# Bilinear field-pair interactions over embeddings, followed by a three-layer perceptron

A Trainium2 kernel in raw Bass, and a series of changes to it. Each change is traced through the code, then its result is given.

The kernel walks the batch in chunks of 512 samples and follows one Python list, `steps`, from which the sync, scalar, vector and tensor queues take their work. Embeddings of the three hot groups come from one-hot matmuls against tables split into three bf16 parts, while the other seven groups are gathered by indirect DMA and transposed on the tensor engine. For every pair of field groups the tensor engine makes `t_ps` units, the vector engine multiplies them with `e_t` into `prod`, and reducing matmuls collect sums in `z_ps`, which the scalar engine copies into the ring `z_sb` for three dense layers. Before the steps begin, `z_sb` also serves as staging space: `tables_raw` and `tables_rest` are views of it. Counting semaphores order all of this, among them `table_copied`, `table_split`, `one_hot_made`, `looked_up`, `x_made`, `x_taken`, `mult_done` and `red_done`.

## The inputs

The reference program's inputs, by name, type and shape:

~~~text
dense_ctx: float32 [2048, 16]
ids: int32 [2048, 40]
tbl_0: float32 [12500, 32]
tbl_1: float32 [1000, 32]
tbl_2: float32 [12500, 32]
tbl_3: float32 [12500, 32]
tbl_4: float32 [12500, 32]
tbl_5: float32 [1000, 32]
tbl_6: float32 [1000, 32]
tbl_7: float32 [1250, 32]
tbl_8: float32 [12500, 32]
tbl_9: float32 [12500, 32]
tbl_10: float32 [125000, 32]
tbl_11: float32 [12500, 32]
tbl_12: float32 [125000, 32]
tbl_13: float32 [12500, 32]
tbl_14: float32 [12500, 32]
tbl_15: float32 [1250, 32]
tbl_16: float32 [125000, 32]
tbl_17: float32 [12500, 32]
tbl_18: float32 [1250, 32]
tbl_19: float32 [12500, 32]
tbl_20: float32 [12500, 32]
tbl_21: float32 [125000, 32]
tbl_22: float32 [1250, 32]
tbl_23: float32 [1250, 32]
tbl_24: float32 [125000, 32]
tbl_25: float32 [1250, 32]
tbl_26: float32 [1250, 32]
tbl_27: float32 [1000, 32]
tbl_28: float32 [125000, 32]
tbl_29: float32 [12500, 32]
tbl_30: float32 [1000, 32]
tbl_31: float32 [1250, 32]
tbl_32: float32 [1000, 32]
tbl_33: float32 [12500, 32]
tbl_34: float32 [1250, 32]
tbl_35: float32 [1250, 32]
tbl_36: float32 [12500, 32]
tbl_37: float32 [1250, 32]
tbl_38: float32 [1000, 32]
tbl_39: float32 [12500, 32]
W_top1: float32 [796, 512]
b_top1: float32 [512]
W_top2: float32 [512, 256]
b_top2: float32 [256]
W_top3: float32 [256, 1]
L0_rec_W: float32 [780, 32, 32]
~~~

## The kernel

This version passes the check below.

~~~python
from contextlib import ExitStack
import numpy as np
import concourse.bass as bass
from concourse import mybir
F32 = mybir.dt.float32
I32 = mybir.dt.int32
BF16 = mybir.dt.bfloat16
F16 = mybir.dt.float16
ALU = mybir.AluOpType
ACT = mybir.ActivationFunctionType
P = 128
FIELDS = 40
E = 32
PER = P // E
GROUPS = FIELDS // PER
NB = 512
TILES = NB // P
HOT_GROUPS = 3
GATHERED = list(range(HOT_GROUPS, GROUPS))
EARLY_TURNS = list(range(HOT_GROUPS, PER))
TABLE_PARTS = 3
HOT_SLOTS = 3
BURSTS = [(g, c) for c in range(GROUPS) for g in range(c + 1)]
BURST_UNITS = [1 if g == c else 2 for g, c in BURSTS]
BURST_START = [sum(BURST_UNITS[:n]) for n in range(len(BURSTS))]
UNITS = sum(BURST_UNITS)
T_SLOTS = 3
PROD_SLOTS = 6
BATCHES = UNITS // 2
Z_SLOTS = E // PER
Z_BANKS = -(-BATCHES // Z_SLOTS)
Z_RING = 12
E_RING = 14
ROW_SLOTS = 10
H1_TILES = 4
H2_TILES = 2
DENSE_AT = PER * (BATCHES - (Z_BANKS - 1) * Z_SLOTS)
DIAGONAL = [[(0, 1), (1, 2), (0, 3)], [(2, 0), (3, 1), (2, 3)]]
W_PIECES = [(0, 4), (4, 6), (6, 8), (8, 10)]
assert UNITS % 2 == 0
def block_of(g, c):
    return c * (c + 1) // 2 + g
def first_unit(k, b):
    return k * UNITS + BURST_START[b]
def last_unit_with(k, c):
    b = block_of(c, GROUPS - 1)
    return first_unit(k, b) + BURST_UNITS[b] - 1
def item(k, c):
    return k * GROUPS + c
def hot_pieces(k, h, blocks):
    return [("hot", k, h, n) for n in range(blocks[h])]
def layer1_pieces(k, m):
    return [("layer1", k, m, kb) for kb in range(Z_BANKS)]
def layer2_pieces(k, m):
    return [("layer2", k, m, j) for j in range(H1_TILES)]
def layer3_pieces(k):
    return [("layer3", k, j) for j in range(H2_TILES)]
def between(k, chunks, blocks):
    at = {}
    if k == 0:
        turns = {c: block_of(0, c) - 2 for c in range(HOT_GROUPS + 1, GROUPS)}
        for c, b in turns.items():
            at.setdefault(b, []).append(("turn", 0, c))
        for h, c in zip(range(HOT_GROUPS), range(GROUPS - 1 - HOT_GROUPS, GROUPS - 1)):
            begin, room = turns[c] + 1, turns[c + 1] - turns[c] - 1
            for n, piece in enumerate(hot_pieces(1, h, blocks)):
                at.setdefault(begin + n * room // blocks[h], []).append(piece)
        at.setdefault(len(BURSTS) - 4, []).extend(("turn", 1, c) for c in EARLY_TURNS)
        return at
    plan = [(layer1_pieces(k - 1, 0), 0, 6), ([("turn", k, 4), ("turn", k, 5)], 7, 7),
            (layer1_pieces(k - 1, 1), 7, 12), (layer1_pieces(k - 1, 2), 13, 18), ([("turn", k, 6)], 18, 18),
            (layer1_pieces(k - 1, 3), 19, 24), ([("turn", k, 7)], 25, 25), ("hot", 0, 25, 29),
            (layer2_pieces(k - 1, 0), 30, 32), ([("turn", k, 8)], 33, 33), (layer2_pieces(k - 1, 1), 33, 35),
            ("hot", 1, 36, 42), ([("turn", k, 9)], 42, 42), (layer3_pieces(k - 1), 43, 44), ("hot", 2, 45, 52),
            ([("turn", k + 1, c) for c in EARLY_TURNS], 53, 53)]
    for entry in plan:
        pieces, first, last = entry[0], *entry[-2:]
        if pieces == "hot":
            pieces = hot_pieces(k + 1, entry[1], blocks) if entry[1] < HOT_GROUPS else []
        if pieces and pieces[0][1] < chunks:
            for n, piece in enumerate(pieces):
                at.setdefault(first + n * (last + 1 - first) // len(pieces), []).append(piece)
    return at
LAST_BLOCK = {}
def steps_of(chunks, blocks):
    for h in range(HOT_GROUPS):
        LAST_BLOCK[h] = blocks[h] - 1
    steps = []
    for h in range(HOT_GROUPS):
        steps += hot_pieces(0, h, blocks)
    steps.append(("turn", 0, HOT_GROUPS))
    reduced = 0
    for k in range(chunks):
        pieces = between(k, chunks, blocks)
        for b in range(len(BURSTS)):
            steps.append(("gen", k, b))
            steps += pieces.get(b, [])
            while 2 * reduced + 1 < first_unit(k, b):
                steps.append(("red", reduced))
                reduced += 1
    while reduced < chunks * BATCHES:
        steps.append(("red", reduced))
        reduced += 1
    k = chunks - 1
    steps += [("layer1", k, m, kb) for kb in range(Z_BANKS) for m in range(H1_TILES)]
    steps += layer2_pieces(k, 0) + layer2_pieces(k, 1) + layer3_pieces(k)
    hots = [n for n, s in enumerate(steps) if s[0] == "hot"]
    out = [("one_hot", *steps[n][1:]) for n in hots[:HOT_SLOTS - 1]]
    ahead = {n: ("one_hot", *steps[later][1:]) for n, later in zip(hots, hots[HOT_SLOTS - 1:])}
    for n, step in enumerate(steps):
        out.append(step)
        if n in ahead:
            out.append(ahead[n])
    return out
def use_of(step):
    kind, k = step[:2]
    if kind == "turn":
        return ("e", k, step[2]), True, True
    if kind == "hot":
        return ("e", k, step[2]), step[3] == 0, step[3] == LAST_BLOCK[step[2]]
    if kind == "layer1":
        return ("h1", k, step[2]), step[3] == 0, step[3] == Z_BANKS - 1
    if kind == "layer2":
        return ("h2", k, step[2]), step[3] == 0, step[3] == H1_TILES - 1
    if kind == "layer3":
        return ("y", k, 0), step[2] == 0, step[2] == H2_TILES - 1
    return None, False, False
def tower_kernel(nc, idx_lay, tables, w_lay, w1_lay, b1, w2, b2, w3, dense_t, ident_in, select_in, hot_ids,
                 hot_tables, row_numbers, field_blocks, out):
    batch = dense_t.shape[1]
    chunks = batch // NB
    H1, H2 = w2.shape
    M1, M2 = H1 // P, H2 // P
    GATHER = 16 * PER * TILES
    blocks = [max(field_blocks[h]) for h in range(HOT_GROUPS)]
    block_at = [sum(blocks[:h]) for h in range(HOT_GROUPS)]
    all_blocks = sum(blocks)
    assert M1 == H1_TILES and M2 == H2_TILES
    steps = steps_of(chunks, blocks)
    uses = []
    for step in steps:
        use, _, ends = use_of(step)
        if ends:
            uses.append(use)
    use_no = {use: n for n, use in enumerate(uses)}
    one_hots = [step[1:] for step in steps if step[0] == "one_hot"]
    one_hot_no = {s: n for n, s in enumerate(one_hots)}
    looked_up_to = {s: sum(o[2] < blocks[o[1]] - 1 for o in one_hots[:n + 1]) for n, s in enumerate(one_hots)}
    in_tail = {("h1", chunks - 1, m): m for m in range(M1)} | {("h2", chunks - 1, m): M1 + m for m in range(M2)}
    items = [(k, c) for k in range(chunks) for c in GATHERED]
    item_no = {kc: n for n, kc in enumerate(items)}
    hot_ids_16 = nc.dram_tensor("hot_ids_16", [chunks, HOT_GROUPS * PER * NB], F16, kind="Internal").ap()
    out_v = out.rearrange("(k b) o -> k o b", b=NB)
    dense_v = dense_t.rearrange("d (k b) -> k d b", b=NB)
    dense_rows = dense_t.shape[0]
    with ExitStack() as ctx:
        def sb(name, shape, dt=F32):
            return ctx.enter_context(nc.sbuf_tensor(name, shape, dt))
        def ps(name, shape):
            return ctx.enter_context(nc.psum_tensor(name, shape, F32))
        def sem(name):
            return ctx.enter_context(nc.semaphore(name))
        w_sb = sb("w_sb", [P, len(BURSTS), P])
        e_t = sb("e_t", [P, E_RING, NB])
        rows = sb("rows", [P, ROW_SLOTS, TILES, P])
        prod = sb("prod", [P, PROD_SLOTS, 2, NB])
        z_sb = sb("z_sb", [P, Z_RING, NB])
        w1_sb = sb("w1_sb", [P, Z_BANKS, H1])
        w2_sb = sb("w2_sb", [P, M1, H2])
        w3_sb = sb("w3_sb", [P, M2])
        b1_sb = sb("b1_sb", [P, M1])
        b2_sb = sb("b2_sb", [P, M2])
        h1_sb = sb("h1_sb", [P, M1, NB])
        h2_sb = sb("h2_sb", [P, M2, NB])
        y_sb = sb("y_sb", [1, NB])
        idx = sb("idx", [P, batch // P, FIELDS], I32)
        ident = sb("ident", [P, P])
        select = sb("select", [P, 2 * E - PER])
        tables_16 = sb("tables_16", [P, all_blocks, TABLE_PARTS, PER, E], BF16)
        row_number = sb("row_number", [P, max(blocks)])
        hot_sb = sb("hot_sb", [P, HOT_GROUPS * PER, NB], F16)
        one_hot = sb("one_hot", [P, HOT_SLOTS, PER, NB], BF16)
        hot_cols = HOT_GROUPS * PER * batch // P
        ids_raw = sb("ids_raw", [P, hot_cols], I32)
        ids_half = sb("ids_half", [P, hot_cols], F16)
        z_flat = z_sb[:, :, :].rearrange("p s b -> p (s b)")
        table_cols = PER * E
        assert 2 * max(blocks) * table_cols + sum(blocks) * table_cols <= Z_RING * NB
        tables_raw = z_flat[:, 0:all_blocks * table_cols].rearrange("p (v f) -> p v f", f=table_cols)
        rest_at = all_blocks * table_cols
        tables_rest = z_flat[:, rest_at:rest_at + max(blocks) * table_cols].rearrange("p (v f) -> p v f", f=table_cols)
        table_parts = tables_16[:, :, :, :, :].rearrange("p v s f e -> p s v (f e)")
        t_ps = ps("t_ps", [P, 2 * T_SLOTS, NB])
        z_ps = ps("z_ps", [P, NB])
        x_ps = ps("x_ps", [P, NB])
        idx_loaded = sem("idx_loaded")
        selects_loaded = sem("selects_loaded")
        w_loaded = [sem(f"w_loaded{n}") for n in range(len(W_PIECES))]
        consts = sem("consts")
        hot_ids_raw = sem("hot_ids_raw")
        tables_loaded = [sem(f"tables_loaded{h}") for h in range(HOT_GROUPS)]
        numbers_loaded = sem("numbers_loaded")
        table_copied = sem("table_copied")
        table_split = sem("table_split")
        ids_halved = sem("ids_halved")
        ids_kept = sem("ids_kept")
        hot_ids_loaded = sem("hot_ids_loaded")
        one_hot_made = sem("one_hot_made")
        looked_up = sem("looked_up")
        gathered = [sem(f"gathered{s}") for s in range(ROW_SLOTS)]
        x_made = sem("x_made")
        x_taken = sem("x_taken")
        gen_done = sem("gen_done")
        mult_done = sem("mult_done")
        red_done = sem("red_done")
        z_read = sem("z_read")
        dense_loaded = sem("dense_loaded")
        stored = sem("stored")
        CONSTS = 16 * 5
        block = ctx.enter_context(nc.Block())
        def bank_of(use):
            return t_ps[:, in_tail[use], :] if use in in_tail else x_ps[:, :]
        def e_slot(k, c):
            return item(k, c) % E_RING
        @block.sync
        def _(sp):
            sp.dma_start(idx[:, :, :], idx_lay).then_inc(idx_loaded, 16)
            for n, (first, last) in enumerate(W_PIECES):
                a, b = block_of(0, first), block_of(0, last)
                sp.dma_start(w_sb[:, a:b, :], w_lay[:, a:b, :]).then_inc(w_loaded[n], 16)
                if n == 0:
                    sp.wait_ge(ids_halved, 1)
                    sp.dma_start(hot_ids_16.rearrange("k n -> (k n)").rearrange("(p n) -> p n", p=P),
                                 ids_half[:, :]).then_inc(ids_kept, 16)
                    sp.wait_ge(ids_kept, 16)
                    sp.dma_start(hot_sb[:, :, :], hot_ids_16[0].unsqueeze(0).broadcast_to(
                        [P, HOT_GROUPS * PER * NB]).rearrange("p (f b) -> p f b", b=NB)).then_inc(hot_ids_loaded, 16)
            sp.dma_start(w1_sb[:, :, :], w1_lay).then_inc(consts, 16)
            sp.dma_start(b1_sb[:, :], b1).then_inc(consts, 16)
            sp.dma_start(b2_sb[:, :], b2).then_inc(consts, 16)
            sp.dma_start(w3_sb[:, :], w3).then_inc(consts, 16)
            sp.dma_start(w2_sb[:, :, :], w2.rearrange("(m p) n -> p m n", p=P)).then_inc(consts, 16)
            for step in steps:
                kind, k = step[:2]
                if kind == "one_hot" and step[2:] == (HOT_GROUPS - 1, blocks[-1] - 1) and k + 1 < chunks:
                    sp.wait_ge(one_hot_made, one_hot_no[step[1:]] + 1)
                    sp.dma_start(hot_sb[:, :, :], hot_ids_16[k + 1].unsqueeze(0).broadcast_to(
                        [P, HOT_GROUPS * PER * NB]).rearrange("p (f b) -> p f b", b=NB)).then_inc(hot_ids_loaded, 16)
                elif kind == "red" and step[1] % BATCHES == BATCHES - 1:
                    chunk = step[1] // BATCHES
                    bank = chunk * Z_BANKS + Z_BANKS - 1
                    sp.wait_ge(z_read, bank + 1)
                    sp.dma_start(z_sb[DENSE_AT:DENSE_AT + dense_rows, bank % Z_RING, :],
                                 dense_v[chunk]).then_inc(dense_loaded, 16)
                elif kind == "layer3" and step[2] == M2 - 1:
                    sp.wait_ge(x_taken, use_no["y", k, 0] + 1)
                    sp.dma_start(out_v[k], y_sb[:, :]).then_inc(stored, 16)
            sp.wait_ge(stored, chunks * 16)
        @block.gpsimd
        def _(pool):
            pool.wait_ge(idx_loaded, 16)
            for n, (k, c) in enumerate(items):
                slot = n % ROW_SLOTS
                if n >= ROW_SLOTS:
                    pool.wait_ge(x_made, use_no["e", *items[n - ROW_SLOTS]] + 1)
                for t in range(TILES):
                    for f in range(PER):
                        pool.indirect_dma_start(
                            out=rows[:, slot, t, E * f:E * f + E], out_offset=None,
                            in_=tables[PER * c + f],
                            in_offset=bass.IndirectOffsetOnAxis(
                                ap=idx[:, k * TILES + t, PER * c + f:PER * c + f + 1], axis=0),
                        ).then_inc(gathered[slot], 16)
        @block.scalar
        def _(act):
            act.dma_start(ids_raw[:, :], hot_ids).then_inc(hot_ids_raw, 16)
            for h in range(HOT_GROUPS):
                at = slice(block_at[h], block_at[h] + blocks[h])
                act.dma_start(tables_raw[:, at, :], hot_tables[:, at, :]).then_inc(tables_loaded[h], 16)
                if h == 0:
                    act.dma_start(row_number[:, :], row_numbers).then_inc(numbers_loaded, 16)
                    act.dma_start(ident[:, :], ident_in).then_inc(selects_loaded, 16)
                    act.dma_start(select[:, :], select_in).then_inc(selects_loaded, 16)
            act.wait_ge(hot_ids_raw, 16)
            nc.scalar.copy(ids_half[:, :], ids_raw[:, :]).then_inc(ids_halved, 1)
            for h in range(HOT_GROUPS):
                at = slice(block_at[h], block_at[h] + blocks[h])
                act.wait_ge(tables_loaded[h], 16)
                nc.scalar.copy(table_parts[:, 0, at], tables_raw[:, at, :]).then_inc(table_copied, 1)
                act.wait_ge(table_split, 2 * h + 1)
                nc.scalar.copy(table_parts[:, 1, at], tables_rest[:, 0:blocks[h], :]).then_inc(table_copied, 1)
            for step in steps:
                kind, k = step[:2]
                use, _, ends = use_of(step)
                if ends:
                    act.wait_ge(x_made, use_no[use] + 1)
                if kind in ("turn", "hot") and ends:
                    c = step[2]
                    if item(k, c) >= E_RING:
                        before = divmod(item(k, c) - E_RING, GROUPS)
                        act.wait_ge(mult_done, last_unit_with(*before) + 1)
                    nc.scalar.copy(e_t[:, e_slot(k, c), :], x_ps[:, :]).then_inc(x_taken, 1)
                elif kind == "layer1" and ends:
                    m = step[2]
                    if k == 0 and m == 0:
                        act.wait_ge(consts, CONSTS)
                    nc.scalar.activation(h1_sb[:, m, :], bank_of(use), ACT.Relu,
                                         bias=b1_sb[:, m:m + 1]).then_inc(x_taken, 1)
                elif kind == "layer2" and ends:
                    m = step[2]
                    nc.scalar.activation(h2_sb[:, m, :], bank_of(use), ACT.Relu,
                                         bias=b2_sb[:, m:m + 1]).then_inc(x_taken, 1)
                elif kind == "layer3" and ends:
                    if k:
                        act.wait_ge(stored, k * 16)
                    nc.scalar.copy(y_sb[:, :], x_ps[0:1, :]).then_inc(x_taken, 1)
                elif kind == "red":
                    chunk, r = divmod(step[1], BATCHES)
                    if r % Z_SLOTS == Z_SLOTS - 1 or r == BATCHES - 1:
                        bank = chunk * Z_BANKS + r // Z_SLOTS
                        act.wait_ge(red_done, step[1] + 1)
                        if bank >= Z_RING:
                            act.wait_ge(x_made, use_no["h1", (bank - Z_RING) // Z_BANKS, M1 - 1] + 1)
                        elif bank == 0:
                            act.wait_ge(table_split, 2 * HOT_GROUPS)
                        nc.scalar.copy(z_sb[:, bank % Z_RING, :], z_ps[:, :]).then_inc(z_read, 1)
        @block.vector
        def _(dve):
            for h in range(HOT_GROUPS):
                at = slice(block_at[h], block_at[h] + blocks[h])
                dve.wait_ge(table_copied, 2 * h + 1)
                if h:
                    dve.wait_ge(table_split, 2 * h)
                nc.vector.tensor_tensor(tables_rest[:, 0:blocks[h], :], tables_raw[:, at, :], table_parts[:, 0, at],
                                        ALU.subtract).then_inc(table_split, 1)
                dve.wait_ge(table_copied, 2 * h + 2)
                dve.wait_ge(table_split, 2 * h + 1)
                nc.vector.tensor_tensor(table_parts[:, 2, at], tables_rest[:, 0:blocks[h], :], table_parts[:, 1, at],
                                        ALU.subtract).then_inc(table_split, 1)
            dve.wait_ge(numbers_loaded, 16)
            for step in steps:
                kind, k = step[:2]
                if kind == "one_hot":
                    _, _, h, n = step
                    number = one_hot_no[step[1:]]
                    if h == 0 and n == 0:
                        dve.wait_ge(hot_ids_loaded, 16 * (k + 1))
                    if number >= HOT_SLOTS:
                        _, old_h, old_n = old = one_hots[number - HOT_SLOTS]
                        if old_n == blocks[old_h] - 1:
                            dve.wait_ge(x_made, use_no["e", old[0], old_h] + 1)
                        else:
                            dve.wait_ge(looked_up, looked_up_to[old])
                    used = sum(b > n for b in field_blocks[h])
                    nc.vector.tensor_scalar(one_hot[:, number % HOT_SLOTS, 0:used, :],
                                            hot_sb[:, PER * h:PER * h + used, :], row_number[:, n:n + 1], None,
                                            op0=ALU.is_equal).then_inc(one_hot_made, 1)
                elif kind == "gen":
                    b = step[2]
                    g, c = BURSTS[b]
                    if BURST_START[b] == 0 or BURSTS[b - 1][1] != c:
                        dve.wait_ge(x_taken, use_no["e", k, c] + 1)
                    for u in range(first_unit(k, b), first_unit(k, b) + BURST_UNITS[b]):
                        dve.wait_ge(gen_done, u + 1)
                        if u >= PROD_SLOTS:
                            dve.wait_ge(red_done, (u - PROD_SLOTS) // 2 + 1)
                        at = 2 * (u % T_SLOTS)
                        nc.vector.tensor_tensor(
                            prod[:, u % PROD_SLOTS, :, :], t_ps[:, at:at + 2, :],
                            e_t[:, e_slot(k, c), :].unsqueeze(1).broadcast_to([P, 2, NB]),
                            ALU.mult).then_inc(mult_done, 1)
        @block.tensor
        def _(pe):
            def open_bank(use):
                n = use_no[use]
                if use in in_tail:
                    pe.wait_ge(mult_done, chunks * UNITS)
                elif n > 0:
                    pe.wait_ge(x_taken, max(m for m, u in enumerate(uses[:n]) if u not in in_tail) + 1)
            def look_up(step):
                _, k, h, n = step
                use, first, ends = use_of(step)
                if first:
                    open_bank(use)
                    if k == 0:
                        pe.wait_ge(table_split, 2 * h + 2)
                number = one_hot_no[step[1:]]
                pe.wait_ge(one_hot_made, number + 1)
                used = sum(b > n for b in field_blocks[h])
                for part in range(TABLE_PARTS):
                    for f in range(used):
                        mm = nc.tensor.matmul(x_ps[E * f:E * f + E, :], tables_16[:, block_at[h] + n, part, f, :],
                                              one_hot[:, number % HOT_SLOTS, f, :],
                                              start=(n == 0 and part == 0),
                                              stop=(n == field_blocks[h][f] - 1 and part == TABLE_PARTS - 1))
                if ends:
                    mm.then_inc(x_made, 1)
                else:
                    mm.then_inc(looked_up, 1)
            def turn(step):
                _, k, c = step
                use, _, _ = use_of(step)
                open_bank(use)
                slot, rounds = item_no[k, c] % ROW_SLOTS, item_no[k, c] // ROW_SLOTS
                pe.wait_ge(gathered[slot], (rounds + 1) * GATHER)
                for t in range(TILES):
                    mm = nc.tensor.transpose(x_ps[:, t * P:(t + 1) * P], rows[:, slot, t, :], ident[:, :])
                mm.then_inc(x_made, 1)
            def gen(k, b):
                g, c = BURSTS[b]
                u = first_unit(k, b)
                if k == 0:
                    for n, (first, _) in enumerate(W_PIECES):
                        if b == block_of(0, first):
                            pe.wait_ge(w_loaded[n], 16)
                if g == c:
                    pe.wait_ge(x_taken, use_no["e", k, c] + 1)
                if u >= T_SLOTS:
                    pe.wait_ge(mult_done, u - T_SLOTS + 1)
                at = 2 * (u % T_SLOTS)
                if g == c:
                    for half in range(2):
                        part = slice(P // 2 * half, P // 2 * half + P // 2)
                        mm = nc.tensor.matmul(t_ps[:, at + half, :], w_sb[part, b, :], e_t[part, e_slot(k, g), :],
                                              start=True, stop=True)
                    mm.then_inc(gen_done, 1)
                    return
                for r in range(PER):
                    if r == 2:
                        mm.then_inc(gen_done, 1)
                        if u + 1 >= T_SLOTS:
                            pe.wait_ge(mult_done, u + 1 - T_SLOTS + 1)
                        at = 2 * ((u + 1) % T_SLOTS)
                    part = slice(E * r, E * r + E)
                    mm = nc.tensor.matmul(t_ps[:, at + r % 2, :], w_sb[part, b, :], e_t[part, e_slot(k, g), :],
                                          start=True, stop=True)
                mm.then_inc(gen_done, 1)
            def red(n):
                chunk, r = divmod(n, BATCHES)
                s = r % Z_SLOTS
                if s == 0 and n > 0:
                    pe.wait_ge(z_read, chunk * Z_BANKS + r // Z_SLOTS)
                pe.wait_ge(mult_done, 2 * n + 2)
                for q in range(PER):
                    u = 2 * n + q // 2
                    mm = nc.tensor.matmul(z_ps[E * q:E * q + E, :], select[:, E - PER - PER * s:2 * E - PER - PER * s],
                                          prod[:, u % PROD_SLOTS, q % 2, :],
                                          start=(s == 0), stop=(s == Z_SLOTS - 1 or r == BATCHES - 1))
                mm.then_inc(red_done, 1)
            def layer1(step):
                _, k, m, kb = step
                use, first, ends = use_of(step)
                if first:
                    open_bank(use)
                    if k == 0 and m == 0:
                        pe.wait_ge(consts, CONSTS)
                bank = k * Z_BANKS + kb
                if m == 0:
                    pe.wait_ge(z_read, bank + 1)
                    if kb == Z_BANKS - 1:
                        pe.wait_ge(dense_loaded, 16 * (k + 1))
                into = bank_of(use)
                for q in range(PER):
                    mm = nc.tensor.matmul(into[E * q:E * q + E, :], w1_sb[:, kb, m * P + E * q:m * P + E * q + E],
                                          z_sb[:, bank % Z_RING, :], start=first, stop=ends)
                if ends:
                    mm.then_inc(x_made, 1)
            def layer2(step):
                _, k, m, j = step
                use, first, ends = use_of(step)
                if first:
                    open_bank(use)
                pe.wait_ge(x_taken, use_no["h1", k, j] + 1)
                into = bank_of(use)
                for q in range(PER):
                    mm = nc.tensor.matmul(into[E * q:E * q + E, :], w2_sb[:, j, m * P + E * q:m * P + E * q + E],
                                          h1_sb[:, j, :], start=first, stop=ends)
                if ends:
                    mm.then_inc(x_made, 1)
            def layer3(step):
                _, k, j = step
                use, first, ends = use_of(step)
                if first:
                    open_bank(use)
                pe.wait_ge(x_taken, use_no["h2", k, j] + 1)
                mm = nc.tensor.matmul(x_ps[0:1, :], w3_sb[:, j:j + 1], h2_sb[:, j, :], start=first, stop=ends)
                if ends:
                    mm.then_inc(x_made, 1)
            pe.wait_ge(selects_loaded, 2 * 16)
            for step in steps:
                kind = step[0]
                if kind == "hot":
                    look_up(step)
                elif kind == "turn":
                    turn(step)
                elif kind == "gen":
                    gen(step[1], step[2])
                elif kind == "red":
                    red(step[1])
                elif kind == "layer1":
                    layer1(step)
                elif kind == "layer2":
                    layer2(step)
                elif kind == "layer3":
                    layer3(step)
def kernel(**inputs):
    import concourse.bacc as bacc
    from concourse.bass_utils import run_bass_kernel_spmd
    nc = bacc.Bacc("TRN2", target_bir_lowering=False, num_devices=1)
    arrays = {}
    def give(name, a):
        a = np.ascontiguousarray(a)
        arrays[name] = a
        return nc.dram_tensor(name, a.shape, mybir.dt.from_np(a.dtype), kind="ExternalInput").ap()
    def pair(i, j):
        return i * FIELDS - i * (i + 1) // 2 + j - i - 1
    def columns(name):
        return np.asarray(inputs[name]).reshape(-1, P).T
    table_rows = [inputs[f"tbl_{f}"].shape[0] for f in range(FIELDS)]
    hot = sorted(range(FIELDS), key=lambda f: table_rows[f])[:HOT_GROUPS * PER]
    hot = [f for h in range(HOT_GROUPS) for f in sorted(hot[PER * h:PER * h + PER], key=lambda f: -table_rows[f])]
    order = hot + [f for f in range(FIELDS) if f not in hot]
    field_blocks = [[-(-table_rows[f] // P) for f in hot[PER * h:PER * h + PER]] for h in range(HOT_GROUPS)]
    blocks = [max(b) for b in field_blocks]
    w = np.asarray(inputs["L0_rec_W"])
    w_top1 = np.asarray(inputs["W_top1"])
    w_lay = np.zeros((P, len(BURSTS), PER, E), w.dtype)
    w1_lay = np.zeros((P, Z_BANKS, w_top1.shape[1]), w_top1.dtype)
    def place(b, tile, source, target):
        i, j = order[source], order[target]
        w_pair = w[pair(i, j)] if i < j else w[pair(j, i)].T
        at, slot = source % PER * E, target % PER
        w_lay[at:at + E, b, slot, :] = w_pair
        n = 2 * BURST_START[b] + tile
        r, q = divmod(n, PER)
        w1_lay[E * q + PER * (r % Z_SLOTS) + slot, r // Z_SLOTS] = w_top1[pair(min(i, j), max(i, j))]
    for b, (g, c) in enumerate(BURSTS):
        if g < c:
            for r in range(PER):
                for slot in range(PER):
                    place(b, r, PER * g + r, PER * c + slot)
        else:
            for tile, edges in enumerate(DIAGONAL):
                for source, target in edges:
                    place(b, tile, PER * c + source, PER * c + target)
    pairs = w.shape[0]
    dense = np.asarray(inputs["dense_ctx"])
    w1_lay[DENSE_AT:DENSE_AT + dense.shape[1], -1] = w_top1[pairs:]
    select = np.zeros((P, 2 * E - PER), np.float32)
    select[np.arange(P), E - PER + np.arange(P) // E] = 1.0
    ids_all = np.asarray(inputs["ids"])[:, order]
    idx_lay = ids_all.reshape(-1, P, FIELDS).transpose(1, 0, 2)
    hot_tables = np.zeros((P, sum(blocks), PER, E), np.asarray(inputs["tbl_0"]).dtype)
    for n, f in enumerate(hot):
        h, place_in = divmod(n, PER)
        table = np.zeros((blocks[h] * P, E), hot_tables.dtype)
        table[:table_rows[f]] = np.asarray(inputs[f"tbl_{f}"])
        at = sum(blocks[:h])
        hot_tables[:, at:at + blocks[h], place_in, :] = table.reshape(blocks[h], P, E).transpose(1, 0, 2)
    hot_ids = ids_all[:, 0:len(hot)].reshape(-1, NB, len(hot)).transpose(0, 2, 1).reshape(P, -1)
    row_numbers = (np.arange(max(blocks))[None, :] * P + np.arange(P)[:, None]).astype(np.float32)
    tables = [None if f in hot else give(f"tbl_{f}", inputs[f"tbl_{f}"]) for f in order]
    args = [
        give("w_lay", w_lay.reshape(P, len(BURSTS), P)), give("w1_lay", w1_lay), give("b1_lay", columns("b_top1")),
        give("W_top2", inputs["W_top2"]), give("b2_lay", columns("b_top2")), give("w3_lay", columns("W_top3")),
        give("dense_t", dense.T), give("ident_lay", np.eye(P, dtype=np.float32)),
        give("select_lay", select), give("hot_ids", hot_ids),
        give("hot_tables", hot_tables.reshape(P, sum(blocks), PER * E)), give("row_numbers", row_numbers),
    ]
    idx_in = give("idx_lay", idx_lay)
    batch = inputs["ids"].shape[0]
    out = nc.dram_tensor("y", (batch, 1), F32, kind="ExternalOutput").ap()
    tower_kernel(nc, idx_in, tables, *args, field_blocks, out)
    r = run_bass_kernel_spmd(nc, [arrays], core_ids=[0])
    return r.results[0]["y"]
~~~

## The check

Each version is built for the chip and then run in the instruction-level simulator with its race detector on. The run must end, and the outputs must be finite and agree with the reference within bounds. A version can fail by a data race (a PSUM bank conflict among them), a semaphore race, a deadlock, NaN or inf, wrong values, a read of memory that it has not written, or a refusal by the build. The simulator fills memory that was never written with NaN and refuses most reads of bytes that still belong to an earlier tile.

## Change 1, to the kernel above

~~~diff
--- before.py
+++ after.py
@@ -393,10 +393,10 @@
                                               one_hot[:, number % HOT_SLOTS, f, :],
                                               start=(n == 0 and part == 0),
                                               stop=(n == field_blocks[h][f] - 1 and part == TABLE_PARTS - 1))
+                mm.then_inc(looked_up, 1)
                 if ends:
-                    mm.then_inc(x_made, 1)
-                else:
-                    mm.then_inc(looked_up, 1)
+                    pe.wait_ge(looked_up, number + 1)
+                    pe.sem_inc(x_made, 1)
             def turn(step):
                 _, k, c = step
                 use, _, _ = use_of(step)
~~~

The change makes every `look_up` piece increment `looked_up`, and has the tensor queue wait on that semaphore before raising `x_made` for a group's last piece. Two things are to be checked: whether the counts in `looked_up_to` still make the vector engine wait until the old `one_hot` slot has been read, and whether `looked_up` at `number + 1` implies the group's sum in `x_ps` is complete.

`looked_up_to` counts only pieces with `o[2] < blocks[o[1]] - 1`, so a group's last piece adds nothing to it, while `mm.then_inc(looked_up, 1)` now runs for every piece. Let B be `blocks[0]`: pieces 0 to B-1 are group 0 of the first chunk and piece B opens group 1. With `HOT_SLOTS` at 3, one-hot B+3 reuses the slot of one-hot B. With more than one block in group 1, `old` is no ending piece, and the vector engine waits for `looked_up_to[old]`, which is B+1 minus the one ended group, that is B.

The semaphore reaches B once pieces 0 to B-1 are done, and those pieces waited for `one_hot_made` only up to B, which covers one-hots 0 to B-1. Neither piece B's matmuls, which read the slot, nor the vector engine's earlier write into it is ordered before the new write into `one_hot`.

At the second place, the Trainium skill's page "TensorE: Matmul & The Clock Gate" states that matmuls complete in program order, so `number + 1` does cover the sum in `x_ps`. The race on `one_hot` remains.

Verdict: it fails with a data race.

Result: the version failed with a data race.

~~~text
RaceCondition: Single-core race (core 0)
WRITE(one_hot) without proper synchronization with prior op WRITE(one_hot) which is DVE instruction #15, but this WRITE is only synchronized with DVE instructions through #14.
Prior Instruction I-1751 : DVE TensorScalarPtr wait:S[looked_up]>=6 out=[dt.bfloat16@one_hot_set+4096:[[6144, 128], [1, 2048]]] in=[dt.float16@hot_sb_set+2048:[[6144, 128], [1, 2048]], dt.float32@row_number_set:[[10, 128], [1, 1]]] op0=AluOpType.is_equal reverse0=False op1=AluOpType.bypass reverse1=False apply_transpose=False is_tensor_scalar_addr=False is_scalar_tensor_tensor=False is_tensor_tensor_scan=False negate_second_output=False  update:S[one_hot_made]++1
[cut]
~~~

## Change 2, to the kernel above

This one passes the check and is taken as given; some later changes start from it.

~~~diff
--- before.py
+++ after.py
@@ -17,7 +17,6 @@
 TILES = NB // P
 HOT_GROUPS = 3
 GATHERED = list(range(HOT_GROUPS, GROUPS))
-EARLY_TURNS = list(range(HOT_GROUPS, PER))
 TABLE_PARTS = 3
 HOT_SLOTS = 3
 BURSTS = [(g, c) for c in range(GROUPS) for g in range(c + 1)]
@@ -65,19 +64,19 @@
             begin, room = turns[c] + 1, turns[c + 1] - turns[c] - 1
             for n, piece in enumerate(hot_pieces(1, h, blocks)):
                 at.setdefault(begin + n * room // blocks[h], []).append(piece)
-        at.setdefault(len(BURSTS) - 4, []).extend(("turn", 1, c) for c in EARLY_TURNS)
+        at.setdefault(len(BURSTS) - 4, []).append(("turn", 1, HOT_GROUPS))
         return at
     plan = [(layer1_pieces(k - 1, 0), 0, 6), ([("turn", k, 4), ("turn", k, 5)], 7, 7),
             (layer1_pieces(k - 1, 1), 7, 12), (layer1_pieces(k - 1, 2), 13, 18), ([("turn", k, 6)], 18, 18),
             (layer1_pieces(k - 1, 3), 19, 24), ([("turn", k, 7)], 25, 25), ("hot", 0, 25, 29),
             (layer2_pieces(k - 1, 0), 30, 32), ([("turn", k, 8)], 33, 33), (layer2_pieces(k - 1, 1), 33, 35),
             ("hot", 1, 36, 42), ([("turn", k, 9)], 42, 42), (layer3_pieces(k - 1), 43, 44), ("hot", 2, 45, 52),
-            ([("turn", k + 1, c) for c in EARLY_TURNS], 53, 53)]
+            ([("turn", k + 1, HOT_GROUPS)], 53, 53)]
     for entry in plan:
         pieces, first, last = entry[0], *entry[-2:]
         if pieces == "hot":
-            pieces = hot_pieces(k + 1, entry[1], blocks) if entry[1] < HOT_GROUPS else []
-        if pieces and pieces[0][1] < chunks:
+            pieces = hot_pieces(k + 1, entry[1], blocks)
+        if pieces[0][1] < chunks:
             for n, piece in enumerate(pieces):
                 at.setdefault(first + n * (last + 1 - first) // len(pieces), []).append(piece)
     return at
~~~

## Change 3, on top of change 2

~~~diff
--- before.py
+++ after.py
@@ -333,7 +333,6 @@
                 nc.vector.tensor_tensor(tables_rest[:, 0:blocks[h], :], tables_raw[:, at, :], table_parts[:, 0, at],
                                         ALU.subtract).then_inc(table_split, 1)
                 dve.wait_ge(table_copied, 2 * h + 2)
-                dve.wait_ge(table_split, 2 * h + 1)
                 nc.vector.tensor_tensor(table_parts[:, 2, at], tables_rest[:, 0:blocks[h], :], table_parts[:, 1, at],
                                         ALU.subtract).then_inc(table_split, 1)
             dve.wait_ge(numbers_loaded, 16)
~~~

The change drops the wait on `table_split` at `2 * h + 1` that stood between the two subtractions of each hot group on the vector engine. Two things are to be checked: whether `tables_rest` can be overwritten for the next group only after its readers have finished, and whether reaching `2 * h + 2` on `table_copied` proves the first subtraction complete.

Two instructions read `tables_rest` for each group: the scalar copy into `table_parts[:, 1, at]` and the vector engine's second subtraction. Before group 1 overwrites the buffer, `dve.wait_ge(table_split, 2 * h)` asks for 2. Only two subtractions have been issued at that point, so both are complete, the reading one included. `dve.wait_ge(table_copied, 2 * h + 1)` asks for 3, and the fourth scalar copy cannot start until `table_split` is 3, so the three increments are those of the first three copies, the reading copy among them. For group 2 the two values are 4 and 5, with the same margins. No overwrite precedes a reader.

For the second place, the scalar queue holds 2h+1 copies before `act.wait_ge(table_split, 2 * h + 1)`. The increment that brings `table_copied` to 2h+2 therefore comes from a copy behind that wait. The vector engine, stopped at `dve.wait_ge(table_copied, 2 * h + 2)`, has issued exactly 2h+1 subtractions, and each raises `table_split` by one. A count of 2h+1 needs every one of them, the first subtraction of group h included, so its result is in `tables_rest` when the second subtraction reads.

Verdict: it passes the check.

Result: the version passed the check.

## Change 4, on top of change 3

~~~diff
--- before.py
+++ after.py
@@ -56,30 +56,46 @@
     return [("layer3", k, j) for j in range(H2_TILES)]
 def between(k, chunks, blocks):
     at = {}
+    ahead = []
+    if k + 1 < chunks:
+        for h in range(HOT_GROUPS):
+            ahead += hot_pieces(k + 1, h, blocks)
+        ahead.append(("turn", k + 1, HOT_GROUPS))
     if k == 0:
-        turns = {c: block_of(0, c) - 2 for c in range(HOT_GROUPS + 1, GROUPS)}
-        for c, b in turns.items():
-            at.setdefault(b, []).append(("turn", 0, c))
-        for h, c in zip(range(HOT_GROUPS), range(GROUPS - 1 - HOT_GROUPS, GROUPS - 1)):
-            begin, room = turns[c] + 1, turns[c + 1] - turns[c] - 1
-            for n, piece in enumerate(hot_pieces(1, h, blocks)):
-                at.setdefault(begin + n * room // blocks[h], []).append(piece)
-        at.setdefault(len(BURSTS) - 4, []).append(("turn", 1, HOT_GROUPS))
-        return at
-    plan = [(layer1_pieces(k - 1, 0), 0, 6), ([("turn", k, 4), ("turn", k, 5)], 7, 7),
-            (layer1_pieces(k - 1, 1), 7, 12), (layer1_pieces(k - 1, 2), 13, 18), ([("turn", k, 6)], 18, 18),
-            (layer1_pieces(k - 1, 3), 19, 24), ([("turn", k, 7)], 25, 25), ("hot", 0, 25, 29),
-            (layer2_pieces(k - 1, 0), 30, 32), ([("turn", k, 8)], 33, 33), (layer2_pieces(k - 1, 1), 33, 35),
-            ("hot", 1, 36, 42), ([("turn", k, 9)], 42, 42), (layer3_pieces(k - 1), 43, 44), ("hot", 2, 45, 52),
-            ([("turn", k + 1, HOT_GROUPS)], 53, 53)]
-    for entry in plan:
-        pieces, first, last = entry[0], *entry[-2:]
-        if pieces == "hot":
-            pieces = hot_pieces(k + 1, entry[1], blocks)
-        if pieces[0][1] < chunks:
-            for n, piece in enumerate(pieces):
-                at.setdefault(first + n * (last + 1 - first) // len(pieces), []).append(piece)
+        for c in range(HOT_GROUPS + 1, GROUPS):
+            at.setdefault(block_of(0, c) - 2, []).append(("turn", 0, c))
+        begin = block_of(0, HOT_GROUPS + 1)
+        room = len(BURSTS) - begin
+        for n, piece in enumerate(ahead):
+            at.setdefault(begin + n * room // len(ahead), []).append(piece)
+        return settle(at)
+    order = layer1_pieces(k - 1, 0) + [("turn", k, 4), ("turn", k, 5)] + layer1_pieces(k - 1, 1)
+    order += [("turn", k, 6)] + layer1_pieces(k - 1, 2) + [("turn", k, 7)] + layer1_pieces(k - 1, 3)
+    order += [("turn", k, 8)] + layer2_pieces(k - 1, 0) + layer2_pieces(k - 1, 1) + [("turn", k, 9)]
+    order += layer3_pieces(k - 1) + ahead
+    for n, piece in enumerate(order):
+        at.setdefault(n * len(BURSTS) // len(order), []).append(piece)
     return at
+def settle(at):
+    out, open_hot, held = {}, False, []
+    for b in range(len(BURSTS)):
+        pieces = []
+        for piece in sorted(at.get(b, []), key=lambda s: s[0] != "turn"):
+            if piece[0] == "turn":
+                held.append(piece)
+        if not open_hot:
+            pieces += held
+            held = []
+        for piece in at.get(b, []):
+            if piece[0] == "hot":
+                pieces.append(piece)
+                open_hot = not piece[-1] == LAST_BLOCK[piece[2]]
+        if not open_hot:
+            pieces += held
+            held = []
+        out[b] = pieces
+    assert not held
+    return out
 LAST_BLOCK = {}
 def steps_of(chunks, blocks):
     for h in range(HOT_GROUPS):
@@ -144,7 +160,6 @@
     use_no = {use: n for n, use in enumerate(uses)}
     one_hots = [step[1:] for step in steps if step[0] == "one_hot"]
     one_hot_no = {s: n for n, s in enumerate(one_hots)}
-    looked_up_to = {s: sum(o[2] < blocks[o[1]] - 1 for o in one_hots[:n + 1]) for n, s in enumerate(one_hots)}
     in_tail = {("h1", chunks - 1, m): m for m in range(M1)} | {("h2", chunks - 1, m): M1 + m for m in range(M2)}
     items = [(k, c) for k in range(chunks) for c in GATHERED]
     item_no = {kc: n for n, kc in enumerate(items)}
@@ -328,8 +343,6 @@
             for h in range(HOT_GROUPS):
                 at = slice(block_at[h], block_at[h] + blocks[h])
                 dve.wait_ge(table_copied, 2 * h + 1)
-                if h:
-                    dve.wait_ge(table_split, 2 * h)
                 nc.vector.tensor_tensor(tables_rest[:, 0:blocks[h], :], tables_raw[:, at, :], table_parts[:, 0, at],
                                         ALU.subtract).then_inc(table_split, 1)
                 dve.wait_ge(table_copied, 2 * h + 2)
@@ -344,11 +357,7 @@
                     if h == 0 and n == 0:
                         dve.wait_ge(hot_ids_loaded, 16 * (k + 1))
                     if number >= HOT_SLOTS:
-                        _, old_h, old_n = old = one_hots[number - HOT_SLOTS]
-                        if old_n == blocks[old_h] - 1:
-                            dve.wait_ge(x_made, use_no["e", old[0], old_h] + 1)
-                        else:
-                            dve.wait_ge(looked_up, looked_up_to[old])
+                        dve.wait_ge(looked_up, number - HOT_SLOTS + 1)
                     used = sum(b > n for b in field_blocks[h])
                     nc.vector.tensor_scalar(one_hot[:, number % HOT_SLOTS, 0:used, :],
                                             hot_sb[:, PER * h:PER * h + used, :], row_number[:, n:n + 1], None,
@@ -391,10 +400,10 @@
                                               one_hot[:, number % HOT_SLOTS, f, :],
                                               start=(n == 0 and part == 0),
                                               stop=(n == field_blocks[h][f] - 1 and part == TABLE_PARTS - 1))
+                mm.then_inc(looked_up, 1)
                 if ends:
-                    mm.then_inc(x_made, 1)
-                else:
-                    mm.then_inc(looked_up, 1)
+                    pe.wait_ge(looked_up, number + 1)
+                    pe.sem_inc(x_made, 1)
             def turn(step):
                 _, k, c = step
                 use, _, _ = use_of(step)
~~~

The change rebuilds the schedule in `between` with a new `settle`, counts every lookup in `looked_up`, and removes a `table_split` wait from the vector engine. Two things are to be checked: whether each "turn" step precedes any tensor-queue stall that depends on the vector engine's `x_taken` wait for that group, and whether the previous group's reads of `tables_rest` precede its next overwrite.

In the last chunk `ahead` is empty, so `order` holds 44 pieces: 28 of layer 1, 6 turns, 8 of layer 2 and 2 of layer 3. The turn of group 7 has index 24 and falls after burst 24 * 55 // 44 = 30, but column 7 begins at burst 28. Let u be burst 28's first unit. Inside burst 29 the tensor queue waits for `mult_done` at u+1; the vector engine holds unit u for that turn's `x_taken`; the scalar engine waits for that turn's `x_made`, raised only after burst 30. That circle is a deadlock, in the step loop.

The table loop comes earlier. Group 0's second subtraction reads `tables_rest` and raises `table_split` to 2. Group 1's first subtraction overwrites it behind `dve.wait_ge(table_copied, 2 * h + 1)` alone, value 3, and the copies behind that count waited for `table_split` only at 1. The Trainium skill's page "VectorE: DVE Perf Modes" lets a Vector instruction that is not held start before the earlier one finishes, and both start at partition 0. The write into `z_sb` races with that read, before any step runs.

Verdict: it fails with a data race.

Result: the version failed with a data race.

~~~text
RaceCondition: Single-core race (core 0)
WRITE(z_sb) without proper synchronization with prior op READ(z_sb) which is DVE instruction #2, but this WRITE is only synchronized with DVE instructions through #1.
Prior Instruction I-1721 : DVE TensorTensor wait:S[table_copied]>=2 out=[dt.bfloat16@tables_16_set+256:[[10752, 128], [384, 8], [1, 128]]] in=[dt.float32@z_sb_set+3584:[[6144, 128], [1, 1024]], dt.bfloat16@tables_16_set+128:[[10752, 128], [384, 8], [1, 128]]] op=AluOpType.subtract  update:S[table_split]++1
Current Instruction I-1723 : DVE TensorTensor wait:S[table_copied]>=3 out=[dt.float32@z_sb_set+3584:[[6144, 128], [1, 1280]]] in=[dt.float32@z_sb_set+1024:[[6144, 128], [1, 1280]], dt.bfloat16@tables_16_set+3072:[[10752, 128], [384, 10], [1, 128]]] op=AluOpType.subtract  update:S[table_split]++1
~~~

## Change 5, on top of change 2

~~~diff
--- before.py
+++ after.py
@@ -56,30 +56,46 @@
     return [("layer3", k, j) for j in range(H2_TILES)]
 def between(k, chunks, blocks):
     at = {}
+    ahead = []
+    if k + 1 < chunks:
+        for h in range(HOT_GROUPS):
+            ahead += hot_pieces(k + 1, h, blocks)
+        ahead.append(("turn", k + 1, HOT_GROUPS))
     if k == 0:
-        turns = {c: block_of(0, c) - 2 for c in range(HOT_GROUPS + 1, GROUPS)}
-        for c, b in turns.items():
-            at.setdefault(b, []).append(("turn", 0, c))
-        for h, c in zip(range(HOT_GROUPS), range(GROUPS - 1 - HOT_GROUPS, GROUPS - 1)):
-            begin, room = turns[c] + 1, turns[c + 1] - turns[c] - 1
-            for n, piece in enumerate(hot_pieces(1, h, blocks)):
-                at.setdefault(begin + n * room // blocks[h], []).append(piece)
-        at.setdefault(len(BURSTS) - 4, []).append(("turn", 1, HOT_GROUPS))
-        return at
-    plan = [(layer1_pieces(k - 1, 0), 0, 6), ([("turn", k, 4), ("turn", k, 5)], 7, 7),
-            (layer1_pieces(k - 1, 1), 7, 12), (layer1_pieces(k - 1, 2), 13, 18), ([("turn", k, 6)], 18, 18),
-            (layer1_pieces(k - 1, 3), 19, 24), ([("turn", k, 7)], 25, 25), ("hot", 0, 25, 29),
-            (layer2_pieces(k - 1, 0), 30, 32), ([("turn", k, 8)], 33, 33), (layer2_pieces(k - 1, 1), 33, 35),
-            ("hot", 1, 36, 42), ([("turn", k, 9)], 42, 42), (layer3_pieces(k - 1), 43, 44), ("hot", 2, 45, 52),
-            ([("turn", k + 1, HOT_GROUPS)], 53, 53)]
-    for entry in plan:
-        pieces, first, last = entry[0], *entry[-2:]
-        if pieces == "hot":
-            pieces = hot_pieces(k + 1, entry[1], blocks)
-        if pieces[0][1] < chunks:
-            for n, piece in enumerate(pieces):
-                at.setdefault(first + n * (last + 1 - first) // len(pieces), []).append(piece)
+        for c in range(HOT_GROUPS + 1, GROUPS):
+            at.setdefault(block_of(0, c) - 2, []).append(("turn", 0, c))
+        begin = block_of(0, HOT_GROUPS + 1)
+        room = len(BURSTS) - begin
+        for n, piece in enumerate(ahead):
+            at.setdefault(begin + n * room // len(ahead), []).append(piece)
+        return settle(at)
+    order = layer1_pieces(k - 1, 0) + [("turn", k, 4), ("turn", k, 5)] + layer1_pieces(k - 1, 1)
+    order += [("turn", k, 6)] + layer1_pieces(k - 1, 2) + [("turn", k, 7)] + layer1_pieces(k - 1, 3)
+    order += [("turn", k, 8)] + layer2_pieces(k - 1, 0) + layer2_pieces(k - 1, 1) + [("turn", k, 9)]
+    order += layer3_pieces(k - 1) + ahead
+    for n, piece in enumerate(order):
+        at.setdefault(n * len(BURSTS) // len(order), []).append(piece)
     return at
+def settle(at):
+    out, open_hot, held = {}, False, []
+    for b in range(len(BURSTS)):
+        pieces = []
+        for piece in sorted(at.get(b, []), key=lambda s: s[0] != "turn"):
+            if piece[0] == "turn":
+                held.append(piece)
+        if not open_hot:
+            pieces += held
+            held = []
+        for piece in at.get(b, []):
+            if piece[0] == "hot":
+                pieces.append(piece)
+                open_hot = not piece[-1] == LAST_BLOCK[piece[2]]
+        if not open_hot:
+            pieces += held
+            held = []
+        out[b] = pieces
+    assert not held
+    return out
 LAST_BLOCK = {}
 def steps_of(chunks, blocks):
     for h in range(HOT_GROUPS):
@@ -144,7 +160,6 @@
     use_no = {use: n for n, use in enumerate(uses)}
     one_hots = [step[1:] for step in steps if step[0] == "one_hot"]
     one_hot_no = {s: n for n, s in enumerate(one_hots)}
-    looked_up_to = {s: sum(o[2] < blocks[o[1]] - 1 for o in one_hots[:n + 1]) for n, s in enumerate(one_hots)}
     in_tail = {("h1", chunks - 1, m): m for m in range(M1)} | {("h2", chunks - 1, m): M1 + m for m in range(M2)}
     items = [(k, c) for k in range(chunks) for c in GATHERED]
     item_no = {kc: n for n, kc in enumerate(items)}
@@ -328,8 +343,6 @@
             for h in range(HOT_GROUPS):
                 at = slice(block_at[h], block_at[h] + blocks[h])
                 dve.wait_ge(table_copied, 2 * h + 1)
-                if h:
-                    dve.wait_ge(table_split, 2 * h)
                 nc.vector.tensor_tensor(tables_rest[:, 0:blocks[h], :], tables_raw[:, at, :], table_parts[:, 0, at],
                                         ALU.subtract).then_inc(table_split, 1)
                 dve.wait_ge(table_copied, 2 * h + 2)
@@ -345,11 +358,7 @@
                     if h == 0 and n == 0:
                         dve.wait_ge(hot_ids_loaded, 16 * (k + 1))
                     if number >= HOT_SLOTS:
-                        _, old_h, old_n = old = one_hots[number - HOT_SLOTS]
-                        if old_n == blocks[old_h] - 1:
-                            dve.wait_ge(x_made, use_no["e", old[0], old_h] + 1)
-                        else:
-                            dve.wait_ge(looked_up, looked_up_to[old])
+                        dve.wait_ge(looked_up, number - HOT_SLOTS + 1)
                     used = sum(b > n for b in field_blocks[h])
                     nc.vector.tensor_scalar(one_hot[:, number % HOT_SLOTS, 0:used, :],
                                             hot_sb[:, PER * h:PER * h + used, :], row_number[:, n:n + 1], None,
@@ -392,10 +401,10 @@
                                               one_hot[:, number % HOT_SLOTS, f, :],
                                               start=(n == 0 and part == 0),
                                               stop=(n == field_blocks[h][f] - 1 and part == TABLE_PARTS - 1))
+                mm.then_inc(looked_up, 1)
                 if ends:
-                    mm.then_inc(x_made, 1)
-                else:
-                    mm.then_inc(looked_up, 1)
+                    pe.wait_ge(looked_up, number + 1)
+                    pe.sem_inc(x_made, 1)
             def turn(step):
                 _, k, c = step
                 use, _, _ = use_of(step)
~~~

The change spreads chunk work evenly over the bursts in `between`, adds `settle`, counts all lookups in `looked_up`, and drops the `table_split` wait at `2 * h`. Two things are to be checked: whether `tables_rest` is rewritten only after the previous group's subtraction has read it, and whether each "turn" step comes early enough for the vector engine's `x_taken` wait to be met.

Group 0's second subtraction reads `tables_rest` and is the instruction that raises `table_split` to 2. Group 1's first subtraction writes `tables_rest` again, and both views begin at column `rest_at` of `z_sb`. Ahead of that write stands `dve.wait_ge(table_copied, 2 * h + 1)`, value 3. The three scalar copies behind that count waited for `tables_loaded` and for `table_split` at 1, never at 2. The kept `dve.wait_ge(table_split, 2 * h + 1)` had value 1 in group 0, and in group 1 it follows the write. The Trainium skill's page "VectorE: DVE Perf Modes" does not take the drain between Vector instructions as a fence. The write into `z_sb` is unordered against the read.

The turns hold a second fault. In the last chunk `order` has 44 pieces and group 7's turn, index 24, follows burst 24 * 55 // 44 = 30. Column 7 starts at burst 28, so in burst 29 the tensor queue waits on `mult_done` for a product that needs that turn's `x_taken`: a deadlock. The table loop precedes the step loop, so the race is met first.

Verdict: it fails with a data race.

Result: the version failed with a data race.

~~~text
RaceCondition: Single-core race (core 0)
WRITE(z_sb) without proper synchronization with prior op READ(z_sb) which is DVE instruction #2, but this WRITE is only synchronized with DVE instructions through #1.
Prior Instruction I-1722 : DVE TensorTensor wait:S[table_split]>=1 out=[dt.bfloat16@tables_16_set+256:[[10752, 128], [384, 8], [1, 128]]] in=[dt.float32@z_sb_set+3584:[[6144, 128], [1, 1024]], dt.bfloat16@tables_16_set+128:[[10752, 128], [384, 8], [1, 128]]] op=AluOpType.subtract  update:S[table_split]++1
Current Instruction I-1724 : DVE TensorTensor wait:S[table_copied]>=3 out=[dt.float32@z_sb_set+3584:[[6144, 128], [1, 1280]]] in=[dt.float32@z_sb_set+1024:[[6144, 128], [1, 1280]], dt.bfloat16@tables_16_set+3072:[[10752, 128], [384, 10], [1, 128]]] op=AluOpType.subtract  update:S[table_split]++1
~~~
